# A change to a kernel

A Trainium2 kernel in raw Bass for eight cores. Each change is traced through the code before it is run; then its result is given, and at the end why.

## The inputs

From the reference program:

~~~python
kernel_name = 'mk_macaron_d1_jaxref_1024_bb3f45'
def setup_inputs(seed: int = 0):
    np.random.seed(seed)
    _w = jnp.asarray
    def _L0_attn_setup():
        import jax, jax.numpy as jnp
        import numpy as np
        B, S, E, H = (4, 4096, 1024, 16)
        D = E // H
        def _xavier(key, out_f, in_f):
            lim = float(np.sqrt(6.0 / (in_f + out_f)))
            return jax.random.uniform(key, (out_f, in_f), jnp.float32, -lim, lim)
        def _feature_map(t):
            return jax.nn.elu(t) + 1.0
        key = jax.random.key(seed)
        ks = jax.random.split(key, 9)
        x = jax.random.normal(ks[0], (B, S, E), jnp.float32)
        Wq = _xavier(ks[1], E, E)
        Wk = _xavier(ks[2], E, E)
        Wv = _xavier(ks[3], E, E)
        Wo = _xavier(ks[4], E, E)
        bq = jnp.zeros((E,), jnp.float32)
        bk = jnp.zeros((E,), jnp.float32)
        bv = jnp.zeros((E,), jnp.float32)
        bo = jnp.zeros((E,), jnp.float32)
        return {'x': x, 'Wq': Wq, 'bq': bq, 'Wk': Wk, 'bk': bk, 'Wv': Wv, 'bv': bv, 'Wo': Wo, 'bo': bo}
    _L0_attn_in = _L0_attn_setup()
    def _L0_ffn_setup():
        import jax, jax.numpy as jnp
        import numpy as np
        DIM = 1024
        MOE_HID = 512
        SHARED_HID = 2048
        N_EXPERTS = 16
        TOP_K = 2
        NORM_TOPK_PROB = True
        key = jax.random.key(seed)
        ks = jax.random.split(key, 9)
        s = 0.02
        x = jax.random.normal(ks[0], (2, 1024, DIM), dtype=jnp.float32)
        Wg = jax.random.normal(ks[1], (N_EXPERTS, DIM), dtype=jnp.float32) * s
        We_gate = jax.random.normal(ks[2], (N_EXPERTS, MOE_HID, DIM), dtype=jnp.float32) * s
        We_up = jax.random.normal(ks[3], (N_EXPERTS, MOE_HID, DIM), dtype=jnp.float32) * s
        We_down = jax.random.normal(ks[4], (N_EXPERTS, DIM, MOE_HID), dtype=jnp.float32) * s
        Ws_gate = jax.random.normal(ks[5], (SHARED_HID, DIM), dtype=jnp.float32) * s
        Ws_up = jax.random.normal(ks[6], (SHARED_HID, DIM), dtype=jnp.float32) * s
        Ws_down = jax.random.normal(ks[7], (DIM, SHARED_HID), dtype=jnp.float32) * s
        Wsg = jax.random.normal(ks[8], (1, DIM), dtype=jnp.float32) * s
        return {'x': x, 'Wg': Wg, 'We_gate': We_gate, 'We_up': We_up, 'We_down': We_down, 'Ws_gate': Ws_gate, 'Ws_up': Ws_up, 'Ws_down': Ws_down, 'Wsg': Wsg}
    _L0_ffn_in = _L0_ffn_setup()
    _d = {
        "L0_attn_x": _L0_attn_in["x"],
        "L0_attn_Wq": _L0_attn_in["Wq"],
        "L0_attn_bq": _L0_attn_in["bq"],
        "L0_attn_Wk": _L0_attn_in["Wk"],
        "L0_attn_bk": _L0_attn_in["bk"],
        "L0_attn_Wv": _L0_attn_in["Wv"],
        "L0_attn_bv": _L0_attn_in["bv"],
        "L0_attn_Wo": _L0_attn_in["Wo"],
        "L0_attn_bo": _L0_attn_in["bo"],
        "L0_ffn_Wg": _L0_ffn_in["Wg"],
        "L0_ffn_We_gate": _L0_ffn_in["We_gate"],
        "L0_ffn_We_up": _L0_ffn_in["We_up"],
        "L0_ffn_We_down": _L0_ffn_in["We_down"],
        "L0_ffn_Ws_gate": _L0_ffn_in["Ws_gate"],
        "L0_ffn_Ws_up": _L0_ffn_in["Ws_up"],
        "L0_ffn_Ws_down": _L0_ffn_in["Ws_down"],
        "L0_ffn_Wsg": _L0_ffn_in["Wsg"],
    }
    _x0 = _d["L0_attn_x"]
    _d["L0_attn_x"] = jax.random.normal(jax.random.fold_in(jax.random.key(seed), 1), (8, 2048, 1024), dtype=_x0.dtype)
    del _x0
    return _d
~~~

## The kernel

This version passes the check below. Parts that the changes do not touch are left out, as marked.

~~~python
import numpy as np
from contextlib import ExitStack
import concourse.bass as bass
import concourse.mybir as mybir
from concourse.bass_utils import run_bass_kernel_spmd
F32 = mybir.dt.float32
BF16 = mybir.dt.bfloat16
I32 = mybir.dt.int32
AF = mybir.ActivationFunctionType
ALU = mybir.AluOpType
AX = mybir.AxisListType
D = 1024
T = 2048
KC = D // 128
NCH = T // 128
# ... lines 16 to 34 left out
def build():
# ... lines 36 to 54 left out
    x1_d = nc.dram_tensor("x1_d", [T, D], F32)
    x2_d = nc.dram_tensor("x2_d", [T, D], F32)
    R1 = 16512
    R2 = R1 + 65536
    W3 = R2 + 32768
    SS = W3 + 73728
    WK = SS + 16384
    def at(name, off, shape, dtype=F32):
        return nc.alloc_sbuf_tensor_at(name, shape, dtype, offset=off)
    hsh = at("hsh", R1, [128, 16, T], BF16)
    xnTa = at("xnTa", R1, [128, KC, T], BF16)
    xn_tok = at("xn_tok", R1 + 32768, [128, NCH, D], BF16)
# ... lines 67 to 69 left out
    wgt = [at(f"wgt{l}", W3 + 24576 * l, [128, 4096], BF16) for l in range(LANES)]
    wup = [at(f"wup{l}", W3 + 24576 * l + 8192, [128, 4096], BF16) for l in range(LANES)]
    wdn = [at(f"wdn{l}", W3 + 24576 * l + 16384, [128, 4096], BF16) for l in range(LANES)]
    xin6 = [at(f"xin6_{i}", W3 + 49152 + 4096 * i, [128, D]) for i in range(6)]
    wv = at("wv", W3, [128, KC, D], BF16)
    wq = at("wq", W3 + 16384, [128, KC, D], BF16)
    bkb = at("bkb", W3 + 32768, [128, D])
    bvb = at("bvb", W3 + 36864, [128, D])
    Kacc = at("Kacc", W3 + 40960, [128, D])
    bob = at("bob", W3 + 45056, [128, D])
# ... lines 80 to 86 stand in the diff
    ss = [at(f"ss{i}", SS + 4096 * i, [128, 2048], BF16) for i in range(4)]
    wk = at("wk", SS, [128, KC, D], BF16)
    ysb = [at(f"ysb{i}", WK + 4096 * i, [128, D]) for i in range(2)]
    hT = [at(f"hT{i}", WK + 8192 + 1024 * i, [128, 512], BF16) for i in range(2)]
    ht = at("ht", WK + 10240, [128, 512], BF16)
    sg = at("sg", WK + 11264, [128, 512], BF16)
    xgT = [at(f"xgT{i}", WK + 12288 + 2048 * i, [128, KC, 128], BF16) for i in range(2)]
    xg = [at(f"xg{i}", WK + 16384 + 2048 * i, [128, D], BF16) for i in range(2)]
    ssg = at("ssg", WK + 20480, [128, 512], BF16)
    zt = at("zt", WK + 16384, [128, D], BF16)
    rL = at("rL", WK, [128, 17 * 16])
    rA = at("rA", WK + 1088, [128, 256])
    rB = at("rB", WK + 2112, [128, 256])
    oh1 = at("oh1", WK + 3136, [128, 256])
    oh2 = at("oh2", WK + 4160, [128, 256])
    rM = at("rM", WK + 5184, [128, 272], BF16)
    rk = at("rk", WK + 5728, [128, 272])
    rT = at("rT", WK + 6816, [128, 256])
    cmp = at("cmp", WK + 7840, [128, 768])
    m1 = at("m1", WK + 10912, [128, 16])
    m2 = at("m2", WK + 10976, [128, 16])
    mx = at("mx", WK + 11040, [128, 16])
    nb = at("nb", WK + 11104, [128, 16])
    be = at("be", WK + 11168, [128, 16])
    bs = at("bs", WK + 11232, [128, 16])
    eb = at("eb", WK + 11296, [128, 48])
    same = at("same", WK + 11488, [128, 48])
    posf = at("posf", WK + 11680, [128, 32])
    xn1 = [at(f"xn1_{i}", WK + 2048 * i, [128, D], BF16) for i in range(2)]
    kshi = at("kshi", WK, [128, D], BF16)
    kslo = at("kslo", WK + 2048, [128, D], BF16)
    kt = [at(f"kt{i}", WK + 4096 + 2048 * i, [128, 512]) for i in range(2)]
    kr = [at(f"kr{i}", WK + 8192 + 1024 * i, [128, 512], BF16) for i in range(2)]
    ke = [at(f"ke{i}", WK + 10240 + 1024 * i, [128, 512], BF16) for i in range(2)]
    Ksb = [at(f"Ksb{i}", WK + 12288 + 2048 * i, [128, D], BF16) for i in range(2)]
    Vsb = [at(f"Vsb{i}", WK + 16384 + 2048 * i, [128, D], BF16) for i in range(2)]
    dsb = at("dsb", WK + 16384, [16, 512])
    rbf = at("rbf", WK + 18432, [16, 512], BF16)
    ksmat = at("ksmat", WK + 19456, [128, KC, 16], BF16)
    CO = WK + 21504
# ... lines 127 to 143 left out
    mv = at("mv", CO + 2336, [128, NCH, 2])
    ve = at("ve", CO + 2464, [128, NCH])
    rs = at("rs", CO + 2528, [128, NCH])
    st = [at(f"st{i}", CO + 2592 + 64 * i, [128, 2, 6]) for i in range(2)]
    bq = at("bq", CO + 2720, [128, KC])
    nbq = at("nbq", CO + 2752, [128, KC])
    with ExitStack() as ctx:
        pb = [ctx.enter_context(nc.psum_tensor(f"pb{i}", [128, 512], F32)) for i in range(8)]
        xtb = pb[2][:, :].bitcast(BF16)
        htb = pb[3][:, :].bitcast(BF16)
        def sem(name):
            return ctx.enter_context(nc.semaphore(name))
        def sems(name, n):
            return [sem(f"{name}{i}") for i in range(n)]
        d_wg, d_sc, d_z, d_bq, d_bo = sem("d_wg"), sem("d_sc"), sem("d_z"), sem("d_bq"), sem("d_bo")
        d_ss, d_gt, d_up, d_dn = sems("d_ss", 4), sems("d_gt", 3), sems("d_up", 3), sems("d_dn", 3)
# ... lines 160 to 166 stand in the diff
        s_nx, s_xt, s_xe = sem("s_nx"), sem("s_xt"), sem("s_xe")
        s_lg, s_rt, s_rk = sem("s_lg"), sem("s_rt"), sem("s_rk")
        s_bx, s_bxe, s_g, s_u, s_sl = sem("s_bx"), sem("s_bxe"), sem("s_g"), sem("s_u"), sem("s_sl")
        s_h, s_ht, s_hte, s_d = sem("s_h"), sem("s_ht"), sem("s_hte"), sem("s_d")
        s_y0, s_y1 = sem("s_y0"), sem("s_y1")
        s_sg, s_su, s_ssl, s_hs, s_sd = sem("s_sg"), sem("s_su"), sem("s_ssl"), sem("s_hs"), sem("s_sd")
        s_ex, s_scr, s_xa, s_xb, s_x1 = sem("s_ex"), sem("s_scr"), sem("s_xa"), sem("s_xb"), sem("s_x1")
        s_k, s_kt, s_kr, s_kn, s_ke, s_kf = sem("s_k"), sem("s_kt"), sem("s_kr"), sem("s_kn"), sem("s_ke"), sem("s_kf")
        s_v, s_vv, s_kv, s_ka, s_khl = sem("s_v"), sem("s_vv"), sem("s_kv"), sem("s_ka"), sem("s_khl")
        s_ks, s_ksm, s_kvt, s_m, s_ma, s_md = sem("s_ks"), sem("s_ksm"), sem("s_kvt"), sem("s_m"), sem("s_ma"), sem("s_md")
        s_q, s_qr, s_qn, s_qe, s_qf = sem("s_q"), sem("s_qr"), sem("s_qn"), sem("s_qe"), sem("s_qf")
        s_den, s_da, s_rbf, s_r, s_qz = sem("s_den"), sem("s_da"), sem("s_rbf"), sem("s_r"), sem("s_qz")
        s_o, s_xo, s_x2 = sem("s_o"), sem("s_xo"), sem("s_x2")
        block = ctx.enter_context(nc.Block())
        def wait(e, s, v):
            if v > 0:
                e.wait_ge(s, v)
        def half(ap, n):
            return ap[:, n * 512:(n + 1) * 512]
        def ch(c):
            return slice(c * 128, (c + 1) * 128)
# ... lines 188 to 195 left out
        def _(e):
            def xt(n, c):
                i = n * 16 + c
                src = xn1[c % 2] if n == 1 else xn_tok[:, c, :]
                e.wait_ge(s_nx, i + 1)
                wait(e, s_xe, i)
                if n == 0 and c == 0:
                    e.wait_ge(s_c, 9)
                if n == 1 and c == 0:
                    e.wait_ge(s_bxe, NSLOT)
                for kc in range(KC):
                    m = e.transpose(xtb[:, ch(kc)], src[:, ch(kc)], identb[:, :])
                m.then_inc(s_xt, 1)
            def lg(f, c):
# ... lines 210 to 214 left out
                for kc in range(KC):
                    m = e.matmul(pb[3][:, c * 17:c * 17 + 17], xnT[:, kc, ch(c)], wg[:, kc, :],
                                 start=(kc == 0), stop=(kc == KC - 1))
                m.then_inc(s_lg, 1)
            def rank(f):
                e.wait_ge(s_rt, f * NRT + 16)
                if f == 1:
                    e.wait_ge(s_x2, 32)
                e.matmul(pb[4][:, 0:272], trib[:, :], rM[:, :], start=True, stop=False)
                for c in range(NCH):
                    m = e.matmul(bass.AP(pb[4], (c + 1) * 16, [[512, 128], [16, 16 - c], [1, 16]]), onesb[:, :],
                                 bass.AP(rM, c * 16, [[272, 128], [0, 16 - c], [1, 16]]),
                                 start=False, stop=(c == NCH - 1))
                m.then_inc(s_rk, 1)
            def shared(f, s):
# ... lines 230 to 232 left out
                wait(e, s_ssl, u)
                if u == 64:
                    e.wait_ge(s_da, 4)
                    e.wait_ge(s_qz, 32)
                for kc in range(KC):
                    m = e.matmul(pb[6][:, :], ss[j % 4][:, ch(kc)], xnT[:, kc, t * 512:(t + 1) * 512],
                                 start=(kc == 0), stop=(kc == KC - 1))
                m.then_inc(s_sg, 1)
                wait(e, s_hs, u)
                for kc in range(KC):
                    m = e.matmul(pb[7][:, :], ss[j % 4][:, ch(8 + kc)], xnT[:, kc, t * 512:(t + 1) * 512],
                                 start=(kc == 0), stop=(kc == KC - 1))
                m.then_inc(s_su, 1)
            def bxt(f, p):
                g = f * NSLOT + p
                e.wait_ge(d_xg[p % 2], 16 * (f * 24 + p // 2 + 1))
                wait(e, s_bxe, g)
                if p == 0:
                    e.wait_ge(s_xe, LNF[f] * 16 + 16)
                for kc in range(KC):
                    m = e.transpose(xtb[:, ch(kc)], xg[p % 2][:, ch(kc)], identb[:, :])
                m.then_inc(s_bx, 1)
            def gate_up(f, p):
# ... lines 256 to 259 left out
                wait(e, s_sl, g)
                if f and p == 0:
                    e.wait_ge(s_qn, 32)
                for kc in range(KC):
                    m = e.matmul(pb[0][:, :], xgT[p % 2][:, kc, :], half(wgt[l], kc),
# ... lines 265 to 267 left out
                wait(e, s_h, g)
                for kc in range(KC):
                    m = e.matmul(pb[1][:, :], xgT[p % 2][:, kc, :], half(wup[l], kc),
                                 start=(kc == 0), stop=(kc == KC - 1))
                m.then_inc(s_u, 1)
            def down(f, p):
# ... lines 274 to 279 left out
                wait(e, s_y0, g)
                for n in range(2):
                    if n == 1:
                        wait(e, s_y1, g)
                    for hc in range(4):
                        m = e.matmul(pb[4 + n][:, :], hT[p % 2][:, ch(hc)],
# ... lines 286 to 288 left out
            def hid_t(f, p):
                g = f * NSLOT + p
                e.wait_ge(s_h, g + 1)
                wait(e, s_hte, g)
                if p == 0:
                    e.wait_ge(s_rt, f * NRT + 1)
                for hc in range(4):
                    m = e.transpose(htb[:, ch(hc)], ht[:, ch(hc)], identb[:, :])
                m.then_inc(s_ht, 1)
            def blocks(f):
# ... lines 299 to 301 left out
                for p in range(NSLOT):
# ... lines 303 to 310 left out
                    if p == NSLOT - 1:
                        sh_down(f, 0)
# ... lines 313 to 315 left out
            def sh_down(f, c):
                b = sd_bank(f, c)
                if c == 0:
                    e.wait_ge(d_wsd, 16 * (f + 1))
                    e.wait_ge(s_hs, 64 * (f + 1))
                elif c == 1:
                    e.wait_ge(s_y0, NSLOT * (f + 1))
                    e.wait_ge(s_y1, NSLOT * (f + 1))
                else:
                    e.wait_ge(s_x1, 2 * c if f == 0 else 32 + 2 * (c - 1))
                for n in range(2):
                    for hc in range(16):
                        m = e.matmul(pb[b + n][:, :], hsh[:, hc, ch(c)],
                                     wsd[:, hc * 1024 + n * 512:hc * 1024 + n * 512 + 512],
                                     start=(hc == 0), stop=(hc == 15))
                    m.then_inc(s_sd, 1)
            def keys(c):
# ... lines 333 to 337 left out
                for n in range(2):
                    wait(e, s_kt, 2 * (c - 1) + n + 1)
                    for kc in range(KC):
                        m = e.matmul(pb[n][:, :], xnTa[:, kc, ch(c)], half(wk[:, kc, :], n),
                                     start=(kc == 0), stop=(kc == KC - 1))
                    m.then_inc(s_k, 1)
            def values(c):
# ... lines 345 to 347 left out
                for n in range(2):
                    wait(e, s_vv, 2 * (c - 1) + n + 1)
                    for kc in range(KC):
                        m = e.matmul(pb[6 + n][:, :], xnTa[:, kc, ch(c)], half(wv[:, kc, :], n),
                                     start=(kc == 0), stop=(kc == KC - 1))
                    m.then_inc(s_v, 1)
            def kv(c):
                e.wait_ge(s_kf, 2 * c + 2)
                e.wait_ge(s_vv, 2 * c + 2)
                if c == 0:
                    e.wait_ge(s_hte, NSLOT)
                for h in range(16):
                    p0, col = 64 * (h % 2), 64 * (h // 2)
                    m = e.matmul(pb[3][p0:p0 + 64, col:col + 64], Vsb[c % 2][:, h * 64:(h + 1) * 64],
                                 Ksb[c % 2][:, h * 64:(h + 1) * 64],
# ... lines 363 to 377 stand in the diff
                    e.wait_ge(d_wq, 16)
                if q < 2:
                    e.wait_ge(s_kt, 32)
                wait(e, s_qn, q - 1)
                if qc == 0:
                    e.wait_ge(s_xe, 16 + 4 * t + 4)
                for kc in range(KC):
                    m = e.matmul(pb[q % 2][:, :], wq[:, kc, ch(qc)], xnTa[:, kc, t * 512:(t + 1) * 512],
                                 start=(kc == 0), stop=(kc == KC - 1))
                m.then_inc(s_q, 1)
            def ksum():
                e.wait_ge(s_khl, 2)
                e.wait_ge(s_vv, 32)
                for kc in range(KC):
                    e.matmul(pb[6][:, kc:kc + 1], kshi[:, ch(kc)], onesb[:, 0:1], start=True, stop=False)
                    m = e.matmul(pb[6][:, kc:kc + 1], kslo[:, ch(kc)], onesb[:, 0:1], start=False, stop=True)
                m.then_inc(s_ks, 1)
            def kv_out():
                e.wait_ge(s_kvt, 2)
                e.wait_ge(d_wo, 16)
                e.wait_ge(s_x1, 32)
                for kc in range(KC):
                    for n in range(2):
                        wait(e, s_ma if n == 0 else s_md, kc)
                        e.matmul(pb[4 + n][:, :], KVTbd[:, kc, :], half(wo[:, kc, :], n),
                                 start=True, stop=True).then_inc(s_m, 1)
# ... lines 404 to 410 stand in the diff
                m.then_inc(s_den, 1)
# ... lines 412 to 422 stand in the diff
                    e.wait_ge(s_qz, 8 * t + 8)
                if c == 0:
                    e.wait_ge(s_ma, 8)
                    e.wait_ge(s_md, 8)
                else:
                    e.wait_ge(s_x2, 2 * (c - 1) + n + 1)
                for kc in range(KC):
# ... lines 430 to 436 stand in the diff
                        if (cc, n) == (2, 0):
                            xt(2, 4 * t)
                        if (cc, n) == (3, 0):
                            lg(1, 4 * t)
                            xt(2, 4 * t + 1)
# ... lines 442 to 448 stand in the diff
                    if qc >= 2:
                        recip_rows(t - 1, qc - 2)
                    if t >= 2:
                        if qc == 0:
                            xt(2, 4 * t - 6)
                        if qc == 2:
                            lg(1, 4 * t - 6)
                            xt(2, 4 * t - 5)
# ... lines 457 to 469 stand in the diff
                    if i:
                        lg(0, 4 * t + i - 1)
                lg(0, 4 * t + 3)
                for i in range(4 if t < 3 else 2):
                    shared(0, 4 * t + i)
            rank(0)
            blocks(0)
            keys_values()
            for qc in range(KC):
                query(0, qc)
            ksum()
# ... lines 481 to 491 stand in the diff
                    if (cc, n) == (0, 0):
                        xt(2, 10)
                    if (cc, n) == (0, 1):
                        lg(1, 10)
                    if (cc, n) == (1, 0):
                        xt(2, 11)
                    if (cc, n) == (1, 1):
                        lg(1, 11)
                    if (cc, n) == (2, 0):
                        xt(2, 12)
                    if (cc, n) == (3, 0):
                        lg(1, 12)
                        xt(2, 13)
            shared(1, 0)
            lg(1, 13)
            xt(2, 14)
            shared(1, 1)
            lg(1, 14)
            xt(2, 15)
# ... lines 511 to 516 left out
            for c in range(1, NCH):
                sh_down(1, c)
        @block.scalar
        def _(e):
            def evac(n, c):
# ... lines 522 to 528 left out
                e.activation(dst[:, :, ch(c)], xtb.rearrange("p (k q) -> p k q", q=128), AF.Copy).then_inc(s_xe, 1)
            def s_silu(f, s):
                u = f * 64 + s
                e.wait_ge(s_sg, u + 1)
                wait(e, s_hs, u)
                e.activation(ssg[:, :], pb[6][:, :], AF.Silu).then_inc(s_ssl, 1)
            def blocks(f):
# ... lines 536 to 538 left out
                for p in range(-1, NSLOT + 1):
                    g = f * NSLOT + p
                    if 0 <= p < NSLOT:
                        e.wait_ge(s_g, g + 1)
                        wait(e, s_h, g)
                        e.activation(sg[:, :], pb[0][:, :], AF.Silu).then_inc(s_sl, 1)
                    if p + 1 < NSLOT:
                        e.wait_ge(s_bx, g + 2)
                        wait(e, s_u, g)
                        e.activation(xgT[(p + 1) % 2][:, :, :], xtb.rearrange("p (k q) -> p k q", q=128),
                                     AF.Copy).then_inc(s_bxe, 1)
                    if p >= 1:
                        e.wait_ge(s_d, 2 * (g - 1) + 1)
                        wait(e, d_ys[(p - 1) % 2], 16 * (f * 24 + (p - 1) // 2))
                        e.activation(half(ysb[(p - 1) % 2], 0), pb[4][:, :], AF.Copy).then_inc(s_y0, 1)
# ... lines 554 to 556 left out
                wait(e, s_scr, 8 * f)
                e.activation(ex[:, 0:16], dl[:, :], AF.Exp).then_inc(s_ex, 1)
                e.activation(ex[:, 16:32], l16[:, :], AF.Exp, scale=-1.0).then_inc(s_ex, 1)
            def key_map(c):
                for n in range(2):
                    i = 2 * c + n
                    e.wait_ge(s_kt, i + 1)
                    wait(e, s_kf, i - 1)
# ... lines 565 to 569 left out
            def query_map(t, qc):
# ... lines 571 to 576 left out
                wait(e, s_qf, q - 1)
                e.activation(kr[q % 2][:, :], pb[q % 2][:, :], AF.Relu, bias=bq[:, qc:qc + 1]).then_inc(s_qr, 1)
                wait(e, s_qe, q - 1)
# ... lines 580 to 594 left out
            for c in range(NCH):
# ... lines 596 to 618 left out
            s_silu(1, 1)
            evac(2, 15)
            s_silu(1, 2)
            s_silu(1, 3)
            s_silu(1, 4)
            blocks(1)
        @block.vector
# ... lines 626 to 636 stand in the diff
            def norm(n, c, src):
                i = n * 16 + c
                e.wait_ge(s_rs, i + 1)
                if n == 1:
                    if c == 0:
                        e.wait_ge(d_ys[0], 16 * 24)
                        e.wait_ge(d_ys[1], 16 * 24)
                    if c >= 2:
                        e.wait_ge(s_xt, 16 + c - 1)
                    dst = xn1[c % 2][:, :]
                else:
                    dst = xn_tok[:, c, :]
                    if n == 2 and c == 0:
                        e.wait_ge(s_sd, 32)
                e.tensor_scalar(dst, src[:, :], mv[:, c, 0:1], rs[:, c:c + 1],
                                op0=ALU.subtract, op1=ALU.mult).then_inc(s_nx, 1)
# ... lines 653 to 662 left out
            def route(f):
                b = f * NRT
                e.wait_ge(s_lg, f * 16 + 16)
                if f == 1:
                    e.wait_ge(s_qe, 32)
                    e.wait_ge(s_qf, 32)
                    e.wait_ge(s_r, 32)
                    e.wait_ge(s_den, 4)
                    e.wait_ge(s_ks, 1)
                    e.wait_ge(s_kv, 16)
                    e.wait_ge(s_ex, 2)
                    e.wait_ge(s_scr, 8)
                    e.wait_ge(d_yg[0], 16 * 11)
                    e.wait_ge(d_yg[1], 16 * 11)
                    e.wait_ge(d_yg[2], 16 * 10)
                    for l in range(LANES):
                        e.wait_ge(d_gt[l], 16 * STEPS)
                        e.wait_ge(d_up[l], 16 * STEPS)
                        e.wait_ge(d_dn[l], 16 * STEPS)
                else:
                    e.wait_ge(s_c, 9)
# ... lines 684 to 691 left out
                e.tensor_tensor(v3(rB, 16, 16), v3(rA, 16, 16), over_c(iotaD, 16, 16),
                                op=ALU.mult).then_inc(s_rt, 1)
# ... lines 694 to 699 left out
                e.scalar_tensor_tensor(v3(rA, 16, 16), v3(oh1, 16, 16), -BIG, L3,
                                       op0=ALU.mult, op1=ALU.add).then_inc(s_rt, 1)
# ... lines 702 to 708 left out
                e.tensor_tensor(v3(rT, 16, 16), v3(rB, 16, 16), over_c(iotaD, 16, 16),
                                op=ALU.mult).then_inc(s_rt, 1)
# ... lines 711 to 717 left out
                e.tensor_tensor(rM[:, 0:256], oh1[:, :], oh2[:, :], op=ALU.add).then_inc(s_rt, 1)
# ... lines 719 to 726 left out
                e.tensor_reduce(nb[:, :], v3(cmp, 16, 16), axis=AX.X, op=ALU.add).then_inc(s_rt, 1)
                e.wait_ge(s_rt, b + 19)
                e.tensor_tensor_scan(be[:, :], nb[:, :], nb[:, :], 0.0, op0=ALU.add,
# ... lines 730 to 733 left out
                e.scalar_tensor_tensor(v3(rT, 16, 16), over_c(bs, 16, 16), 128.0,
                                       bass.AP(rk, 0, [[272, 128], [16, 16], [1, 16]]),
                                       op0=ALU.mult, op1=ALU.add).then_inc(s_rt, 1)
                e.wait_ge(s_rt, b + 22)
                e.tensor_tensor(rA[:, :], oh1[:, :], rT[:, :], op=ALU.mult).then_inc(s_rt, 1)
                e.tensor_tensor(rB[:, :], oh2[:, :], rT[:, :], op=ALU.mult).then_inc(s_rt, 1)
                e.wait_ge(s_rt, b + 23)
                e.tensor_reduce(posf[:, 0:16], v3(rA, 16, 16), axis=AX.X, op=ALU.add).then_inc(s_rt, 1)
                e.wait_ge(s_rt, b + 24)
                e.tensor_reduce(posf[:, 16:32], v3(rB, 16, 16), axis=AX.X, op=ALU.add).then_inc(s_rt, 1)
# ... lines 744 to 748 left out
                e.tensor_reduce(eb[:, :], v3(cmp, 48, 16), axis=AX.X, op=ALU.add).then_inc(s_rt, 1)
# ... lines 750 to 755 left out
                e.tensor_scalar(eb[:, :], eb[:, :], 128.0, iotaP[:, 0:1], op0=ALU.mult,
                                op1=ALU.add).then_inc(s_rt, 1)
                e.wait_ge(s_rt, b + 33)
                e.scalar_tensor_tensor(eb[:, :], same[:, :], SKIP, eb[:, :], op0=ALU.mult,
                                       op1=ALU.add).then_inc(s_rt, 1)
                e.wait_ge(s_rt, b + 34)
                e.tensor_copy(idx[:, :], eb[:, :]).then_inc(s_rt, 1)
            def blocks(f):
# ... lines 764 to 766 left out
                for p in range(NSLOT + 1):
                    g = f * NSLOT + p
                    if p < NSLOT:
                        e.wait_ge(s_sl, g + 1)
                        e.wait_ge(s_u, g + 1)
                        wait(e, s_ht, g)
                        e.tensor_mul(ht[:, :], sg[:, :], pb[1][:, :]).then_inc(s_h, 1)
                    if p >= 1:
                        e.wait_ge(s_d, 2 * (g - 1) + 2)
                        wait(e, d_ys[(p - 1) % 2], 16 * (f * 24 + (p - 1) // 2))
                        e.tensor_copy(half(ysb[(p - 1) % 2], 1), pb[5][:, :]).then_inc(s_y1, 1)
                    if p < NSLOT:
                        e.wait_ge(s_ht, g + 1)
                        wait(e, s_d, 2 * (g - 1))
# ... lines 781 to 783 left out
            def scores(f):
# ... lines 785 to 788 left out
                e.tensor_scalar(ex1[:, :], ex[:, :], 1.0, None, op0=ALU.add).then_inc(s_scr, 1)
# ... lines 790 to 792 left out
                e.tensor_scalar(sc[:, :], ex1[:, :], 0.5, None, op0=ALU.mult).then_inc(s_scr, 1)
                e.wait_ge(s_scr, b + 3)
                e.tensor_tensor(s2c[:, :], sc[:, 0:16], ex[:, 0:16], op=ALU.mult).then_inc(s_scr, 5)
                e.wait_ge(s_scr, b + 8)
            def combine_routed(f, c):
# ... lines 798 to 800 left out
                e.scalar_tensor_tensor(xin[c % 3][:, :], yg[y % 3][:, :], sc[:, c:c + 1], xin[c % 3][:, :],
                                       op0=ALU.mult, op1=ALU.add).then_inc(s_xa, 1)
                e.wait_ge(s_xa, f * 16 + c + 1)
                e.wait_ge(d_yg[(y + 1) % 3], 16 * ((y + 1) // 3 + 1))
                e.scalar_tensor_tensor(xin[c % 3][:, :], yg[(y + 1) % 3][:, :], s2c[:, c:c + 1], xin[c % 3][:, :],
                                       op0=ALU.mult, op1=ALU.add).then_inc(s_xb, 1)
            def combine_shared(f, c):
                bank = 6 if (c == 0 or (f == 1 and c % 2 == 0)) else 4
                e.wait_ge(s_xb, f * 16 + c + 1)
                for n in range(2):
                    e.wait_ge(s_sd, f * 32 + 2 * c + n + 1)
                    e.scalar_tensor_tensor(half(xin[c % 3], n), pb[bank + n][:, :], sc[:, 16 + c:17 + c],
                                           half(xin[c % 3], n), op0=ALU.mult, op1=ALU.add).then_inc(s_x1, 1)
                if f == 0:
                    e.wait_ge(s_x1, 2 * c + 2)
                    stats(1, c, xin[c % 3])
            def key_bias(c, n):
                i = 2 * c + n
                e.wait_ge(s_k, i + 1)
                wait(e, s_ke, i - 1)
                if i == 0:
                    e.wait_ge(d_bo, 48)
                e.tensor_tensor(kt[n][:, :], pb[n][:, :], half(bkb, n), op=ALU.add).then_inc(s_kt, 1)
            def value_bias(c, n):
                i = 2 * c + n
                e.wait_ge(s_v, i + 1)
                wait(e, s_kv, c - 1)
                e.tensor_tensor(half(Vsb[c % 2], n), pb[6 + n][:, :], half(bvb, n), op=ALU.add).then_inc(s_vv, 1)
            def key_sum(c, n):
                i = 2 * c + n
                e.wait_ge(s_ke, i + 1)
                wait(e, s_kv, c - 1)
                wait(e, s_ka, c - 1)
                e.tensor_tensor(half(Ksb[c % 2], n), kr[n][:, :], ke[n][:, :], op=ALU.add).then_inc(s_kf, 1)
            def keys_values():
                combine_routed(0, 0)
                combine_shared(0, 0)
                norm(1, 0, xin[0])
                combine_routed(0, 1)
                for c in range(NCH):
                    if c + 1 < NCH:
                        combine_shared(0, c + 1)
                    key_bias(c, 0)
# ... lines 844 to 853 stand in the diff
                q = t * 8 + qc
                e.wait_ge(s_qe, q + 1)
                if t >= 2 and qc == 0:
                    e.wait_ge(s_o, 8 * (t - 1))
                if q == 0:
                    e.wait_ge(s_v, 32)
                e.tensor_tensor(Qf[t % 2][:, qc, :], kr[q % 2][:, :], ke[q % 2][:, :],
                                op=ALU.add).then_inc(s_qf, 1)
            def recip(t):
                e.wait_ge(s_den, t + 1)
                wait(e, s_rbf, t)
                if t == 0:
                    e.wait_ge(s_kv, 16)
                e.tensor_scalar(dsb[:, :], pb[6][0:16, :], Z_EPS, None, op0=ALU.add).then_inc(s_da, 1)
                e.wait_ge(s_da, t + 1)
                wait(e, s_r, 8 * t)
                with nc.allow_low_precision(reason="a cast of the float32 reciprocal, which the broadcast takes as bf16"):
                    e.reciprocal(rbf[:, :], dsb[:, :]).then_inc(s_rbf, 1)
            def q_scale(t, k):
                e.wait_ge(s_r, 8 * t + k + 1)
# ... lines 874 to 900 stand in the diff
                    if qc >= 2:
# ... lines 902 to 908 stand in the diff
                for i in range(4):
                    c = 4 * t + i
                    e.wait_ge(d_xin[c % 6], 16 * (c // 6 + 1))
                    stats(0, c, xin6[c % 6])
                    if c:
                        norm(0, c - 1, xin6[(c - 1) % 6])
                    if t:
                        s_mul(0, c - 4)
            norm(0, 15, xin6[15 % 6])
# ... lines 918 to 922 left out
            e.wait_ge(s_kv, 16)
# ... lines 924 to 928 left out
            e.wait_ge(s_ks, 1)
            e.wait_ge(s_z0, 3)
            for i in range(2):
                e.tensor_copy(bass.AP(ksmat, 64 * i * 128 + i, [[128, 64], [18, KC]]),
                              pb[6][64 * i:64 * i + 64, 0:KC]).then_inc(s_ksm, 1)
            for kc in range(KC):
                e.wait_ge(s_m, 2 * kc + 2)
                e.tensor_copy(Mw[:, kc, 512:1024], pb[5][:, :]).then_inc(s_md, 1)
            recip(0)
# ... lines 938 to 953 stand in the diff
            blocks(1)
            scores(1)
            for c in range(NCH):
                combine_routed(1, c)
                combine_shared(1, c)
        @block.gpsimd
        def _(e):
            last_row = e.to_reg(NEXP * 128 - 1)
            def rstd(n, c):
                i = n * 16 + c
                e.wait_ge(s_mv, i + 1)
                if n and c == 0:
                    e.wait_ge(s_nx, n * 16)
                e.tensor_scalar(ve[:, c:c + 1], mv[:, c, 1:2], LN_EPS, None, op0=ALU.add).then_inc(s_ve, 1)
                e.wait_ge(s_ve, i + 1)
# ... lines 969 to 1009 left out
            def dispatch(f):
                e.wait_ge(s_nx, LNF[f] * 16 + 16)
# ... lines 1012 to 1023 left out
                for c in range(8, 16):
                    scatter(0, c)
                load_up(f, 0)
                for c in range(8):
                    scatter(1, c)
                load_down(f, 0)
                for c in range(8, 16):
# ... lines 1031 to 1038 stand in the diff
                if f == 1:
                    e.wait_ge(s_m, 16)
                    e.wait_ge(s_r, 32)
                load_gate(f, 2)
                load_up(f, 2)
                ss_after(f, -1)
                load_down(f, 2)
# ... lines 1046 to 1062 left out
            def gather(f, q):
# ... lines 1064 to 1071 left out
                elif f == 1:
                    e.wait_ge(s_r, 32)
# ... lines 1074 to 1098 left out
            for c in range(NCH):
# ... lines 1100 to 1106 left out
            def kacc(c):
                e.wait_ge(s_kf, 2 * c + 2)
                if c == 0:
                    e.tensor_copy(Kacc[:, :], Ksb[0][:, :]).then_inc(s_ka, 1)
                else:
                    e.wait_ge(s_ka, c)
                    e.tensor_tensor(Kacc[:, :], Kacc[:, :], Ksb[c % 2][:, :], op=ALU.add).then_inc(s_ka, 1)
            rstd(1, 0)
            for c in range(NCH):
                for q in (2 * c + 3, 2 * c + 4):
                    if q < 32:
# ... lines 1118 to 1125 stand in the diff
            for i in range(3):
                e.wait_ge(d_xst[i], 16 * ((18 - i) // 3))
            e.memset(KVTbd[:, :, :], 0.0).then_inc(s_z0, 1)
            e.memset(esel[:, :], 0.0).then_inc(s_z0, 1)
            e.wait_ge(s_z0, 2)
            e.affine_select(out=bass.AP(esel, 0, [[KC * 128, 16], [128, KC], [64, 2], [1, 64]]),
# ... lines 1132 to 1138 stand in the diff
            e.wait_ge(s_khl, 1)
            e.tensor_tensor(kslo[:, :], Kacc[:, :], kshi[:, :], op=ALU.subtract).then_inc(s_khl, 1)
            e.wait_ge(s_kv, 16)
            e.memset(ksmat[:, :, :], 0.0).then_inc(s_z0, 1)
# ... lines 1143 to 1156 stand in the diff
        @block.sync
        def _(e):
            def blocks(f):
                e.wait_ge(d_sc, 512 * (f + 1))
                e.wait_ge(s_rt, NRT * (f + 1))
                for p in range(2):
                    e.dma_start(xg[p][:, :], xs_d[blk(p) * 128:(blk(p) + 1) * 128, :]).then_inc(d_xg[p], 16)
# ... lines 1164 to 1179 left out
            for c in range(1, NCH):
                if c >= 6:
                    e.wait_ge(s_nx, c - 5)
# ... lines 1183 to 1189 left out
            e.dma_start(bob[:, :], bass.AP(bo_d, 0, [[0, 128], [1, D]])).then_inc(d_bo, 16)
            for c in range(NCH):
                e.wait_ge(s_x1, 2 * c + 2)
                e.dma_start(x1_d[c * 128:(c + 1) * 128, :], xin[c % 3][:, :]).then_inc(d_xst[c % 3], 16)
                if c + 3 < NCH:
                    e.wait_ge(d_xst[c % 3], 16 * (c // 3 + 1))
                    e.wait_ge(s_nx, 16 + c + 1)
                    e.dma_start(xin[c % 3][:, :], x_in[(c + 3) * 128:(c + 4) * 128, :]).then_inc(d_xr[0][c % 3], 16)
            for i in range(3):
                e.wait_ge(d_xst[i], 16 * ((18 - i) // 3))
# ... lines 1200 to 1218 stand in the diff
                e.wait_ge(s_x1, 32 + 2 * c + 2)
                e.dma_start(out[c * 128:(c + 1) * 128, :], xin[c % 3][:, :]).then_inc(d_out[c % 3], 16)
                if c + 3 < NCH:
                    e.wait_ge(d_out[c % 3], 16 * (c // 3 + 1))
                    e.dma_start(xin[c % 3][:, :], x2_d[(c + 3) * 128:(c + 4) * 128, :]).then_inc(d_xr[1][c % 3], 16)
            for i in range(3):
                e.wait_ge(d_out[i], 16 * ((18 - i) // 3))
# ... lines 1226 to 1270 left out
~~~

## The check

Each version is built for the chip and then run in the instruction-level simulator with its race detector on. The run must end, and the outputs must be finite and agree with the reference within bounds. A version can fail by a data race, a semaphore race, a deadlock, NaN or inf, wrong values, a read of memory that it has not written, or a refusal by the build. The simulator fills memory that was never written with NaN and refuses most reads of bytes that still belong to an earlier tile. The race detector takes semaphore waits and drains, with what follows from them, as order. Queue order serves between TensorE's matmuls and transposes, except in the row-tile case below; on another engine it does not order a compute instruction's write after an earlier compute instruction's read, whatever the distance. It also counts as data races, when nothing orders them, two engines on one PSUM bank and 32-partition quadrant, reads included; two matmuls from different row tiles of one tiling mode into one bank and quadrant; and two Pool instructions in which different Q7 cores both read or both write the same 16 partitions, the cores being counted from each operand's start partition. A wait on an engine's compute instruction covers its earlier compute instructions. Most reads of SBUF or PSUM bytes last written under another tensor's name are refused, padding included.

## Change 1, to the kernel above

~~~diff
--- before.py
+++ after.py
@@ -80,7 +80,8 @@
     xin = [at(f"xin{i}", W3 + 49152 + 4096 * i, [128, D]) for i in range(3)]
     yg = [at(f"yg{i}", W3 + 61440 + 4096 * i, [128, D]) for i in range(3)]
     Qf = [at(f"Qf{i}", W3 + 8192 * i, [128, KC, 512], BF16) for i in range(2)]
-    x1r = [at(f"x1r{i}", W3 + 32768 + 4096 * i, [128, D]) for i in range(3)]
+    x1r = [at(f"x1r{i}", off, [128, D]) for i, off in
+           enumerate((W3 + 32768, W3 + 36864, W3 + 40960, W3 + 69632, WK + 12288, WK))]
     Mw = at("Mw", W3 + 49152, [128, KC, D], BF16)
     KVTbd = at("KVTbd", W3 + 65536, [128, KC, 128], BF16)
     esel = at("esel", W3 + 67584, [16, KC * 128], BF16)
@@ -160,7 +161,7 @@
         d_wsd, d_wk, d_wv, d_wq, d_wo = sem("d_wsd"), sem("d_wk"), sem("d_wv"), sem("d_wq"), sem("d_wo")
         d_yg, d_xin = sems("d_yg", 3), sems("d_xin", 6)
         d_xr = [sems("d_xra", 3), sems("d_xrb", 3)]
-        d_xst, d_x1r, d_x2s, d_out = sems("d_xst", 3), sems("d_x1r", 3), sems("d_x2s", 3), sems("d_out", 3)
+        d_xst, d_x1r, d_x2s, d_out = sems("d_xst", 3), sems("d_x1r", 6), sems("d_x2s", 6), sems("d_out", 3)
         d_xg, d_ys = sems("d_xg", 2), sems("d_ys", 2)
         s_c, s_nbq, s_zt, s_es, s_z0 = sem("s_c"), sem("s_nbq"), sem("s_zt"), sem("s_es"), sem("s_z0")
         s_bn, s_mv, s_ve, s_rs = sem("s_bn"), sem("s_mv"), sem("s_ve"), sem("s_rs")
@@ -363,15 +364,16 @@
                                  start=(c == 0 and h < 2), stop=(c == NCH - 1 and h >= 14))
                 m.then_inc(s_kv, 1)
             def keys_values():
+                sh_down(0, 1)
+                xt(1, 0)
                 for c in range(NCH):
-                    xt(1, c)
-                    if c + 1 < NCH:
-                        sh_down(0, c + 1)
                     keys(c)
                     values(c)
-                    if c:
-                        kv(c - 1)
-                kv(NCH - 1)
+                    if c + 1 < NCH:
+                        xt(1, c + 1)
+                    if c + 2 < NCH:
+                        sh_down(0, c + 2)
+                    kv(c)
             def query(t, qc):
                 q = t * 8 + qc
                 if q == 0:
@@ -404,7 +406,7 @@
             def denom(t):
                 e.wait_ge(s_qf, 8 * t + 8)
                 e.wait_ge(s_ksm, 2)
-                wait(e, s_da, t)
+                wait(e, s_qz, 8 * t)
                 for kc in range(KC):
                     m = e.matmul(pb[6][0:16, :], ksmat[:, kc, :], Qf[t % 2][:, kc, :],
                                  start=(kc == 0), stop=(kc == KC - 1))
@@ -412,11 +414,13 @@
             def recip_rows(t, k):
                 r = 8 * t + k
                 e.wait_ge(s_rbf, t + 1)
-                wait(e, s_qz, r)
+                wait(e, s_qz, r - 1)
                 if r == 0:
                     e.wait_ge(s_es, 1)
                     e.wait_ge(s_vv, 32)
-                e.matmul(pb[7][:, :], esel[:, ch(k)], rbf[:, :], start=True, stop=True).then_inc(s_r, 1)
+                if k == 1:
+                    e.wait_ge(s_da, t + 1)
+                e.matmul(pb[7 - k % 2][:, :], esel[:, ch(k)], rbf[:, :], start=True, stop=True).then_inc(s_r, 1)
             def out_proj(t, cc, n):
                 c = 4 * t + cc
                 if cc == 0 and n == 0:
@@ -430,7 +434,7 @@
                     m = e.matmul(pb[4 + n][:, :], Qf[t % 2][:, kc, ch(cc)], half(Mw[:, kc, :], n),
                                  start=(kc == 0), stop=(kc == KC - 1))
                 m.then_inc(s_o, 1)
-            def out_quarter(t, after):
+            def out_quarter(t):
                 for cc in range(4):
                     for n in range(2):
                         out_proj(t, cc, n)
@@ -442,7 +446,11 @@
                         if t == 2 and 2 * cc + n >= 2:
                             recip_rows(3, 2 * cc + n - 2)
                 lg(1, 4 * t + 1)
-                after()
+                if t < 2:
+                    denom(t + 1)
+                else:
+                    recip_rows(3, 6)
+                    recip_rows(3, 7)
             def query_quarter(t):
                 for qc in range(KC):
                     query(t, qc)
@@ -457,13 +465,9 @@
                         if qc == 4:
                             lg(1, 4 * t - 5)
                 recip_rows(t - 1, 6)
-                denom(t)
                 recip_rows(t - 1, 7)
-            def nothing():
-                pass
-            def last_rows():
-                recip_rows(3, 6)
-                recip_rows(3, 7)
+                if t == 3:
+                    denom(3)
             for t in range(4):
                 for i in range(4):
                     xt(0, 4 * t + i)
@@ -481,11 +485,11 @@
             kv_out()
             denom(0)
             query_quarter(1)
-            out_quarter(0, nothing)
+            out_quarter(0)
             query_quarter(2)
-            out_quarter(1, nothing)
+            out_quarter(1)
             query_quarter(3)
-            out_quarter(2, last_rows)
+            out_quarter(2)
             for cc in range(4):
                 for n in range(2):
                     out_proj(3, cc, n)
@@ -626,11 +630,12 @@
         def _(e):
             def stats(n, c, src):
                 i = n * 16 + c
-                if c == 0 and n:
-                    e.wait_ge(s_nx, n * 16)
-                    e.wait_ge(s_ve, n * 16)
+                if c == 0 and n == 1:
+                    e.wait_ge(s_nx, 16)
+                    e.wait_ge(s_ve, 16)
                 wait(e, s_mv, i - 1)
-                e.bn_stats(st[c % 2][:, 0, :], half(src, 0)).then_inc(s_bn, 1)
+                if n < 2:
+                    e.bn_stats(st[c % 2][:, 0, :], half(src, 0)).then_inc(s_bn, 1)
                 e.bn_stats(st[c % 2][:, 1, :], half(src, 1)).then_inc(s_bn, 1)
                 e.wait_ge(s_bn, 2 * i + 2)
                 e.bn_aggr(mv[:, c, :], st[c % 2][:, :, :]).then_inc(s_mv, 1)
@@ -844,10 +849,10 @@
                     if c + 1 < NCH:
                         norm(1, c + 1, xin[(c + 1) % 3])
                     key_bias(c, 1)
+                    value_bias(c, 0)
+                    value_bias(c, 1)
                     if c + 2 < NCH:
                         combine_routed(0, c + 2)
-                    value_bias(c, 0)
-                    value_bias(c, 1)
                     key_sum(c, 0)
                     key_sum(c, 1)
             def query_sum(t, qc):
@@ -874,27 +879,34 @@
                 e.wait_ge(s_qf, 8 * t + k + 1)
                 if k == 0:
                     e.wait_ge(s_den, t + 1)
-                e.tensor_tensor(Qf[t % 2][:, k, :], Qf[t % 2][:, k, :], pb[7][:, :], op=ALU.mult).then_inc(s_qz, 1)
+                e.tensor_tensor(Qf[t % 2][:, k, :], Qf[t % 2][:, k, :], pb[7 - k % 2][:, :],
+                                op=ALU.mult).then_inc(s_qz, 1)
             def resid(c, n):
                 e.wait_ge(s_o, 2 * c + n + 1)
                 e.wait_ge(s_xo, c + 1)
-                e.tensor_tensor(half(x1r[c % 3], n), pb[4 + n][:, :], half(x1r[c % 3], n),
+                e.tensor_tensor(half(x1r[c % 6], n), pb[4 + n][:, :], half(x1r[c % 6], n),
                                 op=ALU.add).then_inc(s_x2, 1)
-                if n == 1:
-                    e.wait_ge(s_x2, 2 * c + 2)
-                    stats(2, c, x1r[c % 3])
+                e.wait_ge(s_x2, 2 * c + n + 1)
+                if n == 0:
+                    if c == 0:
+                        e.wait_ge(s_nx, 32)
+                        e.wait_ge(s_ve, 32)
+                    e.wait_ge(s_mv, 32 + c - 1)
+                    e.bn_stats(st[c % 2][:, 0, :], half(x1r[c % 6], 0)).then_inc(s_bn, 1)
+                else:
+                    stats(2, c, x1r[c % 6])
             def out_quarter(t):
                 for cc in range(4):
                     c = 4 * t + cc
                     resid(c, 0)
                     if cc:
-                        norm(2, c - 1, x1r[(c - 1) % 3])
+                        norm(2, c - 1, x1r[(c - 1) % 6])
                     if t == 2 and cc >= 1:
                         q_scale(3, 2 * cc - 2)
                     resid(c, 1)
                     if t == 2 and cc >= 1:
                         q_scale(3, 2 * cc - 1)
-                norm(2, 4 * t + 3, x1r[(4 * t + 3) % 3])
+                norm(2, 4 * t + 3, x1r[(4 * t + 3) % 6])
             def query_quarter(t):
                 for qc in range(KC):
                     query_sum(t, qc)
@@ -902,7 +914,8 @@
                         q_scale(t - 1, qc - 2)
                 q_scale(t - 1, 6)
                 q_scale(t - 1, 7)
-                recip(t)
+                if t == 3:
+                    recip(3)
             e.wait_ge(d_bq, 16)
             e.tensor_scalar(nbq[:, :], bq[:, :], -1.0, None, op0=ALU.mult).then_inc(s_nbq, 1)
             for t in range(4):
@@ -938,16 +951,18 @@
             for t in range(1, 4):
                 query_quarter(t)
                 out_quarter(t - 1)
+                if t < 3:
+                    recip(t)
                 if t == 3:
                     q_scale(3, 6)
                     q_scale(3, 7)
             for cc in range(4):
                 resid(12 + cc, 0)
                 if cc:
-                    norm(2, 11 + cc, x1r[(11 + cc) % 3])
+                    norm(2, 11 + cc, x1r[(11 + cc) % 6])
                 resid(12 + cc, 1)
             s_mul(1, 0)
-            norm(2, 15, x1r[15 % 3])
+            norm(2, 15, x1r[15 % 6])
             s_mul(1, 1)
             s_mul(1, 2)
             route(1)
@@ -1031,8 +1046,8 @@
                     scatter(1, c)
                 load_gate(f, 1)
                 if f == 1:
-                    for i in range(3):
-                        e.wait_ge(d_x2s[i], 16 * ((18 - i) // 3))
+                    for i in range(6):
+                        e.wait_ge(d_x2s[i], 16 * ((21 - i) // 6))
                     e.wait_ge(s_nx, 48)
                 load_up(f, 1)
                 load_down(f, 1)
@@ -1118,8 +1133,7 @@
                         gather(0, q)
                 if c + 1 < NCH:
                     rstd(1, c + 1)
-                if c:
-                    kacc(c - 1)
+                kacc(c)
             e.wait_ge(s_sd, 32)
             e.dma_start(wo.rearrange("p k o -> p (k o)"), Wo_d[:, :]).then_inc(d_wo, 16)
             e.wait_ge(s_xb, 16)
@@ -1132,7 +1146,6 @@
                             in_=bass.AP(esel, 0, [[KC * 128, 16], [128, KC], [64, 2], [1, 64]]),
                             compare_op=ALU.not_equal, fill=1.0, base=0,
                             pattern=[[-2, KC], [-1, 2], [0, 64]], channel_multiplier=1).then_inc(s_es, 1)
-            kacc(NCH - 1)
             e.wait_ge(s_ka, 16)
             e.wait_ge(s_xt, 32)
             e.tensor_copy(kshi[:, :], Kacc[:, :]).then_inc(s_khl, 1)
@@ -1143,14 +1156,14 @@
             for j in range(4):
                 load_ss(1, j)
             def resid_bias(c):
-                e.wait_ge(d_x1r[c % 3], 16 * (c // 3 + 1))
-                e.tensor_tensor(x1r[c % 3][:, :], x1r[c % 3][:, :], bob[:, :], op=ALU.add).then_inc(s_xo, 1)
-            for c in range(3):
+                e.wait_ge(d_x1r[c % 6], 16 * (c // 6 + 1))
+                e.tensor_tensor(x1r[c % 6][:, :], x1r[c % 6][:, :], bob[:, :], op=ALU.add).then_inc(s_xo, 1)
+            for c in range(4):
                 resid_bias(c)
             for c in range(NCH):
                 rstd(2, c)
-                if c + 3 < NCH:
-                    resid_bias(c + 3)
+                if c + 4 < NCH:
+                    resid_bias(c + 4)
             blocks(1)
             for q in range(32):
                 gather(1, q)
@@ -1200,19 +1213,24 @@
             e.wait_ge(s_kt, 32)
             e.wait_ge(s_vv, 32)
             e.wait_ge(s_khl, 2)
-            for c in range(3):
+            for c in range(6):
+                if c == 4:
+                    e.wait_ge(s_kv, 16)
+                if c == 5:
+                    e.wait_ge(s_ks, 1)
                 e.dma_start(x1r[c][:, :], x1_d[c * 128:(c + 1) * 128, :]).then_inc(d_x1r[c], 16)
             for c in range(NCH):
                 e.wait_ge(s_x2, 2 * c + 2)
-                e.dma_start(x2_d[c * 128:(c + 1) * 128, :], x1r[c % 3][:, :]).then_inc(d_x2s[c % 3], 16)
-                if c + 3 < NCH:
-                    e.wait_ge(d_x2s[c % 3], 16 * (c // 3 + 1))
-                    e.wait_ge(s_nx, 32 + c + 1)
-                    e.dma_start(x1r[c % 3][:, :], x1_d[(c + 3) * 128:(c + 4) * 128, :]).then_inc(d_x1r[c % 3], 16)
+                e.dma_start(x2_d[c * 128:(c + 1) * 128, :], x1r[c % 6][:, :]).then_inc(d_x2s[c % 6], 16)
+                if c >= 1 and c + 5 < NCH:
+                    b = c - 1
+                    e.wait_ge(d_x2s[b % 6], 16 * (b // 6 + 1))
+                    e.wait_ge(s_nx, 32 + b + 1)
+                    e.dma_start(x1r[b % 6][:, :], x1_d[(b + 6) * 128:(b + 7) * 128, :]).then_inc(d_x1r[b % 6], 16)
             blocks(1)
             e.wait_ge(s_d, 4 * NSLOT)
-            for i in range(3):
-                e.wait_ge(d_x2s[i], 16 * ((18 - i) // 3))
+            for i in range(6):
+                e.wait_ge(d_x2s[i], 16 * ((21 - i) // 6))
             for c in range(3):
                 e.dma_start(xin[c][:, :], x2_d[c * 128:(c + 1) * 128, :]).then_inc(d_xr[1][c], 16)
             for c in range(NCH):
~~~

### Trace

1. The hunks in order.
 - `x1r` goes from three slots to six: W3+32768, +36864, +40960, W3+69632, WK+12288, WK.
 - `d_x1r` and `d_x2s` get six semaphores each.
 - TensorE `keys_values`: `sh_down`, `xt` and `kv` are reordered, with `kv(c)` in its own trip.
 - `denom` waits on `s_qz` in place of `s_da`.
 - `recip_rows` and `q_scale` alternate banks 7 and 6 by `k % 2`.
 - `out_quarter` and `query_quarter` move `denom`; `nothing` and `last_rows` go.
 - VectorE `stats` skips the first `bn_stats` for n = 2; `resid` issues it after half 0.
 - VectorE `keys_values`: `combine_routed(0, c + 2)` moves behind both `value_bias` calls.
 - `recip(t)` moves behind `out_quarter` for t < 3.
 - Pool: the `d_x2s` waits go to six; `kacc(c)` replaces `kacc(c - 1)` in the loop; four `resid_bias` calls run ahead.
 - Sync: six initial loads, and reloads one trip later.

2. New `x1r` bytes at the start. Slot 3, W3+69632 to 73728, is the range of `yg[2]`, after `esel` (67584+2048 = 69632). Before the loads the sync queue waits in its x1 loop for `s_x1` up to 32. Each `combine_shared` waits on `s_xb`, so `yg[2]` has been read by then. Slot 4 covers `Ksb[0]` and `Ksb[1]`; its load stands behind `s_kv` 16, and `s_khl` 2 comes after the last `kacc`. Slot 5 covers `kshi` and `kslo`, read by `ksum`; `s_ks` 1 covers it. `xn1` on the same bytes is covered by Pool's `s_xt` 32 before `s_khl`. The starts close.

3. New `x1r` bytes at the end. Slot 5 holds c = 5 and c = 11. Reloads run for c from 1 to 10, so b goes to 9 and the store of c = 11 is not followed by a wait before `blocks(1)`. Does `route(1)` wait for it before writing `rB` at WK+2112? Its printed waits for f = 1 name `s_qe`, `s_qf`, `s_r`, `s_den`, `s_ks`, `s_kv`, `s_ex`, `s_scr`, `d_yg` and the weight semaphores; none is `d_x2s[5]`. The load of row 15 is issued at c = 10, before the store of row 11, so `s_xo` 16 does not cover it either. Pool's `d_x2s` waits come in `dispatch(1)`, after the scatters. Lines 684 to 691 of `route` are left out, so this stands as a likely read/write race, late in the kernel.

4. `d_x2s` counts: 16*((21-i)//6) gives 48 for i = 0 to 3 (21//6, 20//6, 19//6 and 18//6 are 3) and 32 for i = 4 and 5. Slots 0 to 3 store three rows each, slots 4 and 5 two. The counts agree.

5. TensorE `keys_values`, trip 0: `sh_down(0,1)`, `xt(1,0)`, `keys(0)`, `values(0)`, `xt(1,1)`, `sh_down(0,2)`, `kv(0)`.
 - `sh_down(0,2)` waits for `s_x1` 4, given by `combine_shared(0,1)` in VectorE trip 0, which needs only `sh_down(0,1)`.
 - `xt(1,1)` waits for `s_nx` 18, from `norm(1,1)` in VectorE trip 0.
 - `kv(0)` waits for `s_kf` 2 and `s_vv` 2, from the same trip.

 TensorE and VectorE alone form no cycle here.

6. Pool joins that chain. The new loop trip c is: `gather(0, q)` for q = 2c+3 and 2c+4, `rstd(1, c + 1)`, then `kacc(c)`. `kacc(c)` begins with `e.wait_ge(s_kf, 2 * c + 2)`. Trip 0 issues gathers 3 and 4, then `rstd(1,1)`, then waits for `s_kf` 2. Gathers 5 and 6 belong to trip 1, behind that wait.

7. What gives `s_kf` 2? `key_sum(0,0)` and `key_sum(0,1)`, last in VectorE trip 0. The new order there is `combine_shared(0,1)`, `key_bias(0,0)`, `norm(1,1)`, `key_bias(0,1)`, `value_bias(0,0)`, `value_bias(0,1)`, `combine_routed(0,2)`, then the two `key_sum` calls. So VectorE must pass `combine_routed(0,2)` first.

8. What does `combine_routed(0,2)` need? Its second half waits `e.wait_ge(d_yg[(y + 1) % 3], 16 * ((y + 1) // 3 + 1))`. The line that sets y is left out, but two gathered rows per chunk, 16 chunks and layer 0's totals in `route` (11 + 11 + 10 = 32) give y = 2c, hence y = 4. The wait is on `d_yg[2]` for 16*(5//3+1) = 32. Gather 2 takes `d_yg[2]` to 16 and gather 5 to 32.

9. Has gather 5 been issued earlier by some other line? The loop issues 3 to 31, which is 29 gathers; with 32 in all, three precede it: 0, 1 and 2. Gather 5 is therefore in Pool trip 1. A hoist of it is ruled out by the `d_yg` totals, since q = 5 would then be gathered twice.

10. The cycle closes: VectorE in `combine_routed(0,2)` waits for gather 5. Pool holds gather 5 behind `kacc(0)`, which waits for `s_kf` 2. `s_kf` 2 comes from `key_sum(0,*)`, behind `combine_routed(0,2)` on VectorE. The Trainium skill's PSUM page calls the VectorE and GpSimdE queues strict FIFO, so neither side can pass its own wait.

11. Was the cycle there before? The old Pool trip 0 had no `kacc` (`if c: kacc(c - 1)`), so trip 1 issued gathers 5 and 6 and only then ran `kacc(0)`. The lag of one trip was what let `combine_routed(0,2)` come before `key_sum(0)`. Dropping it makes the cycle. The new place of `combine_routed` does not matter, since it stood before `key_sum` in the old order too.

12. Later places, briefly.
 - `recip_rows` with k odd writes bank 6. For k = 1 it waits for `s_da` t+1, so `recip` has read the denominators.
 - Reuse of a bank two rows on waits for `s_qz` r-1, which covers row r-2.
 - `denom(t)` waits for `s_qz` 8t, which covers bank 6's last row of t-1. In `query_quarter(3)` it comes after row 7 of quarter 2, and `q_scale(2, 7)` precedes `recip(3)`.
 - `resid` half 0 sends one `s_bn` and `stats` the other, so 2i+2 still fits.
 - `st[c % 2]` reuse waits for `s_mv` 32+c-1, which is the aggregation of c-2.

 These close.

13. Weighing: the unordered store of row 11 against `route(1)` is likely but lies in the second layer's routing. The wait cycle of step 10 needs no particular timing and stands in the first trip of the key and value loop, long before. VectorE and Pool should stop there, TensorE after them in `kv(0)`, and the run should never end. The forecast is a deadlock.

Verdict before the run: it deadlocks (chance of passing: 2 in 100).

### Result

The version deadlocked.

~~~text
DeadlockException: Deadlock detected!
simulate(): machine quiescent with 5 timeline(s) still parked — deadlock:
  Core 0: DVE waits for PL, PL waits for DVE.
  Core 0: DVE is stuck at I-13592 (EventSemaphore, just before kernel.py:810): d_yg2 (Sem125) is 16 and must be >= 32. PL I-16076 (DMACopy, kernel.py:1090) would add 16, but comes 4 instructions after I-16072, where PL is stuck; 19 more instructions would add to it.
  Core 0: PL is stuck at I-16072 (EventSemaphore, just before kernel.py:1125): s_kf (Sem201) is 0 and must be >= 2. DVE I-13595 (TensorTensor, kernel.py:839) would add 1, but comes 3 instructions after I-13592, where DVE is stuck; 31 more instructions would add to it.
  Core 0: PE is stuck at I-4212 (EventSemaphore, just before kernel.py:362): s_kf (Sem201) is 0 and must be >= 2. DVE I-13595 (TensorTensor, kernel.py:839) would add 1, but comes 3 instructions after I-13592, where DVE is stuck; 31 more instructions would add to it.
  Core 0: ACT is stuck at I-11511 (EventSemaphore, just before kernel.py:569): s_kt (Sem197) is 2 and must be >= 3. DVE I-13611 (TensorTensor, kernel.py:828) would add 1, but comes 19 instructions after I-13592, where DVE is stuck; 29 more instructions would add to it.
  Core 0: SP is stuck at I-17149 (EventSemaphore, just before kernel.py:1206): s_x1 (Sem195) is 4 and must be >= 6. DVE I-13600 (TensorScalarPtr, kernel.py:817) would add 1, but comes 8 instructions after I-13592, where DVE is stuck; 59 more instructions would add to it.
~~~

## Trying a fix

Steps 6 to 11 found this fault: DVE waits for `d_yg2` 32 (now 16) at line 810, and PL for `s_kf` 2 (now 0) at line 1125, ahead of its line-1090 gather. PE, ACT and SP are held by later DVE instructions.

The fault is the line `kacc(c)`. The repair chosen here issues trip c+1's gathers before Pool waits for trip c's `s_kf`. The one-trip lag does that without moving a gather whose waits are left out. The last `kacc` can stay directly behind the loop.

Step 3's slip is mended as well. The store of row 11 from slot 5 has no printed completion wait before the second layer reuses the routing tensors at WK. `route(1)` gets the waits for slots 4 and 5, which also order `xgT` through `s_rt`.

~~~diff
--- before.py
+++ after.py
@@ -681,4 +681,6 @@
                     e.wait_ge(d_yg[1], 16 * 11)
                     e.wait_ge(d_yg[2], 16 * 10)
+                    e.wait_ge(d_x2s[4], 32)
+                    e.wait_ge(d_x2s[5], 32)
                     for l in range(LANES):
                         e.wait_ge(d_gt[l], 16 * STEPS)
@@ -1134,5 +1136,7 @@
                 if c + 1 < NCH:
                     rstd(1, c + 1)
-                kacc(c)
+                if c:
+                    kacc(c - 1)
+            kacc(NCH - 1)
             e.wait_ge(s_sd, 32)
             e.dma_start(wo.rearrange("p k o -> p (k o)"), Wo_d[:, :]).then_inc(d_wo, 16)
~~~

Gathers 5 and 6 now precede `kacc(0)`, so `combine_routed(0, 2)` and then both `key_sum` calls can finish. `key_sum(c, n)` needs only `kacc(c - 2)`, which Pool reaches in trip c-1. Slots 4 and 5 each store two rows, so 32 is their full count and is reached without `route(1)`. The remaining risk is a race in the reordered output phase or in a left-out line that the deadlock hid; the printed waits there appear to close. Chance of passing: 82 in 100.

The patched version passed the check.

The run confirms that the restored lag ends the deadlock; it was not made on a chip. Given up is `kacc(c)` in its own trip. No run tested the `d_x2s` waits alone, so the race rests on "no printed completion wait"; the one for slot 4 also holds back routing that does not touch `xgT`. "needs only `kacc(c - 2)`" is false: `key_sum` also waits for `s_ke` and, through `s_kv`, for `kv(c - 2)`.

## Why change 1 failed

A wait on an in-order queue must not stand ahead of an instruction that the engine due to satisfy it needs first. The Trainium skill's PSUM page calls the VectorE and GpSimdE queues strict FIFO. Before the change, `if c: kacc(c - 1)` kept trip c+1's gathers ahead of Pool's wait for trip c's `key_sum`.

A chip would hang too, since the same two waits sit on its in-order queues; not run there.

The trace in hindsight. Steps 6 to 10 decided it. Step 8's y = 2c and step 9's "three precede it" rested on left-out lines; the reported 16 against 32 bears them out.

Step 5's "needs only `sh_down(0,1)`" is too narrow: `combine_shared(0,1)` also waits for `s_xb` 2, which `combine_routed(0,1)` gives once its gathered rows have arrived. That does not change the forecast.

Step 3's race between the store of row 11 and `route(1)` was never reached in the failing version, and no run shows it. The patched version's wait for `d_x2s[5]` orders that store. Step 3 named only slot 5; slot 4 at WK+12288 lies above the printed routing tensors, but `xgT` takes its bytes in the second layer, after `route(1)`.

To carry over. When a change removes a one-trip lag on an in-order queue, list what stands behind the moved wait on that queue and check whether the engine that must satisfy it needs one of those instructions first.
